# A change to a kernel

A Trainium2 kernel in raw Bass. Each change is traced through the code before it is run; then its result is given, and at the end why.

## The inputs

From the reference program:

~~~python
kernel_name = 'mk_seq_postln_d2_jaxref_r8_0048f4'
~~~

The reference program's inputs, by name, type and shape:

~~~text
L0_attn_x: float32 [2, 1024, 128]
L0_attn_w_q: float32 [128, 1024]
L0_attn_w_kv: float32 [128, 2048]
L0_attn_w_out: float32 [1024, 128]
L0_attn_b_out: float32 [128]
L0_attn_scale: float32 [1, 16, 1, 1]
L0_ffn_gate_w: float32 [8, 128]
L0_ffn_wg: float32 [8, 512, 128]
L0_ffn_wu: float32 [8, 512, 128]
L0_ffn_wd: float32 [8, 128, 512]
L1_attn_a_log: float32 [128, 16]
L1_attn_b: float32 [128, 16]
L1_attn_c: float32 [128, 16]
L1_attn_dt_w: float32 [128, 128]
L1_attn_dt_b: float32 [128]
L1_attn_conv_w: float32 [128, 1, 3]
L1_attn_conv_b: float32 [128]
L1_ffn_router_w: float32 [8, 128]
L1_ffn_w_fc: float32 [8, 512, 128]
L1_ffn_w_proj: float32 [8, 128, 512]
L1_ffn_shared_fc: float32 [512, 128]
L1_ffn_shared_proj: float32 [128, 512]
~~~

## The kernel

This version passes the check below. Parts that the changes do not touch are left out, as marked.

~~~python
import concourse.bass as bass
from concourse import mybir
from contextlib import ExitStack
F32 = mybir.dt.float32
F16 = mybir.dt.float16
BF16 = mybir.dt.bfloat16
U32 = mybir.dt.uint32
ALU = mybir.AluOpType
ACT = mybir.ActivationFunctionType
AX = mybir.AxisListType.X
P = 128
B, S, D = 2, 1024, 128
T = B * S
NT = T // P
H, DH = 16, 64
QKV = 3 * DH
E = 8
FF = 512
NC = FF // P
DS = 16
EPS = 1e-5
def high(ap):
    return ap.bitcast(BF16)
def wait(eng, sem, count):
    if not isinstance(count, int) or count > 0:
        eng.wait_ge(sem, count)
# ... lines 27 to 52 stand in the diff
    return TURN_AT[j]
def at_slot(place, s, n=PJ):
    return next((j for j in range(n) if place(j) == s), None)
def before(place, s, n=PJ):
    return sum(place(j) < s for j in range(n))
def turn_slot(u):
    return OUT_TURN_AT[u]
def out_slot(u):
    return OUT_AT[u]
def out_unit(s, place):
    for back in (0, 1):
        if (u := at_slot(place, s + 2 * SLOTS * back)) is not None:
            return back, u
    return None
def out_before(s, place):
    return before(place, s) + before(place, s + 2 * SLOTS) - PJ
# ... lines 69 to 77 left out
class Constants:
# ... lines 79 to 85 left out
    def sync(self, eng):
# ... lines 87 to 94 left out
        for b in range(B):
            eng.dma_start(t["xs"][b].rearrange("(j p) c -> p j c", p=P),
                          t["zero"][:, :].unsqueeze(1).to_broadcast([P, TILES, 2 * D])).then_inc(self.s_cleared, 16)
# ... lines 98 to 102 left out
    def gpsimd(self, eng):
# ... lines 104 to 110 left out
        eng.affine_select(out=t["tri16"][:, :], in_=t["ones16"][:, :], compare_op=ALU.is_gt, fill=0.0, base=0,
                          pattern=[[1, P]], channel_multiplier=-1).then_inc(self.s_made, 1)
        eng.wait_ge(self.s_made, 5)
        eng.tensor_scalar(t["starts"][:, :], t["iota"][:, 0:E], float(P), None, ALU.mult).then_inc(self.s_made, 1)
    def vector(self, eng):
        t, s_sum = self.t, self.s_sum
        eng.wait_ge(self.s_loaded, 16 * 9)
        eng.tensor_scalar(self.na[:, :], self.al[:, :], -1.0, None, ALU.mult).then_inc(s_sum, 1)
        eng.scalar_tensor_tensor(out=t["bc"][:, :], in0=self.bb[:, :], scalar=DT_RANGE, in1=self.cc[:, :], op0=ALU.mult,
                                 op1=ALU.mult).then_inc(s_sum, 1)
# ... lines 121 to 124 left out
        eng.tensor_tensor(self.na[:, :], self.mxa[:, :], self.ln[:, :], ALU.add).then_inc(s_sum, 1)
        eng.wait_ge(s_sum, 5)
        eng.tensor_scalar(t["A_step"][:, :], self.na[:, :], -DT_RANGE, None, ALU.mult).then_inc(s_sum, 1)
        eng.tensor_scalar(t["A_least"][:, :], self.na[:, :], -DT_MIN, None, ALU.mult).then_inc(s_sum, 1)
    def scalar(self, eng):
        eng.wait_ge(self.s_sum, 4)
        eng.activation(self.en[:, :], self.ab[:, :], ACT.Exp).then_inc(self.s_exp, 1)
        eng.wait_ge(self.s_exp, 1)
        eng.activation(self.ln[:, :], self.en[:, :], ACT.Ln, bias=1.0).then_inc(self.s_exp, 1)
def attention(nc, io, t):
    es = ExitStack()
    sem = Semaphores(nc, "at")
    def sb(name, shape, dt):
        return es.enter_context(nc.sbuf_tensor(name, shape, dt))
    def ps(name, shape, dt):
        return es.enter_context(nc.psum_tensor(name, shape, dt))
    with es:
        w_hi = sb("w_hi", [P, H * QKV], F16)
        w_lo = sb("w_lo", [P, H * QKV], F16)
        xT_hi = sb("xT_hi", [P, T], F16)
        xT_lo = sb("xT_lo", [P, T], F16)
        wo = sb("wo", [P, H // 2 * D], F32)
        esc = sb("esc", [P, H], F32)
        scl = sb("scl", [P, H], F32)
        cur_esc = sb("cur_esc", [P, 2], F32)
        cur_nesc = sb("cur_nesc", [P, 2], F32)
        raw = sb("raw", [P, 4, 4, QKV], F32)
        sq = sb("sq", [P, 2, 4, 2, DH], F32)
        ss = sb("ss", [P, 2, 4, 2], F32)
        rn = sb("rn", [P, 2, 4, 2], F32)
        nrm = sb("nrm", [P, 2, 4, 2, DH], F32)
        stk = sb("stk", [P, 4, 4, STK], F16)
        QK = sb("QK", [P, 2, 3, T], F16)
        V = sb("V", [P, 2, NT, VW], F16)
# ... lines 159 to 165 stand in the diff
        half = t["half"]
        bout = sb("bout", [P, D], F32)
        w_f32 = QK[:, 1, :, :].rearrange("p k t -> p (k t)").bitcast(F32)
        xT_f32 = Pr[:, 0:2, :, :].rearrange("p a b c -> p (a b c)")
        ss2 = sb("ss2", [P, 2, 4, 2], F32)
        wst = sb("wst", [P, 2 * FF], F32)
        SC = [ps(f"SC{i}", [P, KT, QW], F32) for i in range(2)]
        OP = [ps(f"OP{i}", [P, 512], F32) for i in range(2)]
        M0 = ps("M0", [P, 512], F32)
        M1 = ps("M1", [P, 512], F32)
# ... lines 176 to 179 left out
        s_w_high = sem("s_w_high")
        s_w_low = sem("s_w_low")
        s_x_high = sem("s_x_high")
        s_x_low = sem("s_x_low")
        s_scales = sem("s_scales")
        s_head_scale = sem("s_head_scale")
# ... lines 186 to 192 stand in the diff
        s_projected = sem("s_projected")
        s_raw_read = sem("s_raw_read")
# ... lines 195 to 201 stand in the diff
        s_v_low = sem("s_v_low")
        s_qk_high = sem("s_qk_high")
        s_k_copied = sem("s_k_copied")
# ... lines 205 to 211 stand in the diff
        s_out_added = sem("s_out_added")
        s_residual = sem("s_residual")
        s_half = sem("s_half")
        s_up_loaded = sem("s_up_loaded")
        s_up_high = sem("s_up_high")
        s_up_low = sem("s_up_low")
        s_ident = sem("s_ident")
        s_turned_read_vector = sem("s_turned_read_vector")
        s_turned_read_scalar = sem("s_turned_read_scalar")
        constants = Constants(nc, t, io, sb, sem)
        block = es.enter_context(nc.Block())
# ... lines 223 to 233 stand in the diff
                    constants(eng)
        def projection_bank(h, j):
            return OP[0] if isinstance(h, int) and h == 0 and j % 2 else M0
# ... lines 237 to 243 stand in the diff
            return not (isinstance(i, int) and 2 * i + s // SLOTS >= H - 1)
        def started(i, back):
            return not (isinstance(i, int) and i - back < 0)
        def exists(i, back):
            return started(i, back) and not (ended(i) and not back)
        @block.sync
        def _(eng):
            for c in range(WCH):
                eng.dma_start(w_f32[:, chunk(c)], io["wqkv"][:, chunk(c)]).then_inc(s_w_loaded[c], 16)
                if c == 0:
# ... lines 254 to 256 left out
                    eng.dma_start(scl[:, :], io["scale"].partition_broadcast(P)).then_inc(s_loaded["scl"], 16)
# ... lines 258 to 262 left out
                wait(eng, s_up_low, 2 * i)
                eng.dma_start(wst[:, :], io["up0"][:, bass.ds(2 * FF * i, 2 * FF)]).then_inc(s_up_loaded, 16)
            load(0)
            with eng.Fori(1, H // 2 - 1) as i:
                load(i)
            load(H // 2 - 1)
# ... lines 269 to 280 stand in the diff
                    tile = 2 * j + r
                    out = projection_bank(h, j)[:, QKV * r:QKV * r + QKV]
                    hi, lo = xT_hi[:, P * tile:P * tile + P], xT_lo[:, P * tile:P * tile + P]
                    wh, wl = w_hi[:, bass.ds(QKV * h, QKV)], w_lo[:, bass.ds(QKV * h, QKV)]
                    eng.matmul(out, hi, wh, start=True, stop=False)
                    eng.matmul(out, hi, wl, start=False, stop=False)
                    mm = eng.matmul(out, lo, wh, start=False, stop=True)
                mm.then_inc(s_projected, 1)
            def transposes(h, j):
                g = j // 2
                wait(eng, s_qk_high, 4 * h + g + 1)
                wait(eng, s_k_copied, 4 * h + g + 1)
                wait(eng, s_qk_low, 4 * h + g + 1)
                m1 = M1[:, :].bitcast(F16)
                for kind in range(3):
                    at = (0, 2 * DH, 3 * DH)[kind]
                    for r in range(2):
                        mm = eng.transpose(m1[:, (2 * kind + r) * P:(2 * kind + r + 1) * P],
                                           stk[:, g, 2 * (j % 2) + r, at:at + P], ident16[:, :])
                mm.then_inc(s_turned, 1)
            def scores(i, s):
                n, h, b = 32 * i + s, 2 * i + s // SLOTS, s // SLOTS
# ... lines 303 to 310 stand in the diff
                    rhs = QK[:, b, 0, bat * S + q * QW:bat * S + q * QW + QW]
                    out = SC[s % 2][:, kt, :]
                    eng.matmul(out, QK[:, b, 1, key:key + P], rhs, start=True, stop=False)
                    mm = eng.matmul(out, QK[:, b, 2, key:key + P], rhs, start=False, stop=True)
                mm.then_inc(s_scores, 1)
            def av(i, s):
# ... lines 317 to 335 stand in the diff
                                   start=first, stop=False, skip_group_check=True)
                        mm = eng.matmul(OP[u % 2][:, at:at + 65], lo, V[:, b, tile, 0:65],
                                        start=False, stop=last, skip_group_check=True)
                mm.then_inc(s_av_products, 1)
            def out_transposes(i, u):
                wait(eng, s_outputs, 16 * i + 8 + u + 1)
# ... lines 342 to 344 left out
            def out_product(i, u):
                wait(eng, s_out_turned_read, 8 * i + u + 1)
# ... lines 347 to 350 left out
            def slot(i, s):
                h, sh = 2 * i + s // SLOTS, s % SLOTS
                pj, tp = before(proj_slot, sh), before(tp_slot, sh)
                if not prepares(i, s):
                    pj, tp = (0, 0) if ended(i) or s >= SLOTS else (pj, tp)
                nh = H if not prepares(i, s) else h + 1
                if isinstance(i, int) and i == 0 and s == SLOTS:
                    eng.wait_ge(s_w_low, WCH)
                if not ended(i):
                    scores(i, s)
                if s >= LAG and not ended(i):
                    av(i, s - LAG)
                elif s < LAG and started(i, 1):
                    av(i - 1, s + 2 * SLOTS - LAG)
                if (x := out_unit(s, turn_slot)) and exists(i, x[0]):
                    m1_free(nh, tp, i, s)
                    out_transposes(i - x[0], x[1])
                if (x := out_unit(s, out_slot)) and exists(i, x[0]):
                    if ended(i):
# ... lines 370 to 376 stand in the diff
                        m0_free(h + 1, j, i, s)
                        proj(h + 1, j)
                    if (j := at_slot(tp_slot, sh)) is not None:
                        m1_free(h + 1, j, i, s)
                        transposes(h + 1, j)
            eng.wait_ge(s_w_low, 1)
            eng.wait_ge(s_ident, 4)
            for j in range(PJ):
                eng.wait_ge(s_x_low, j // (PJ // 2) + 1)
                wait(eng, s_squares, j - 1)
                proj(0, j)
            for j in range(PJ):
                m1_free(0, j, 0, 0)
# ... lines 390 to 394 left out
        def _(eng):
            def read_proj(h, hb, j):
                J, G, g, b = 8 * h + j, 4 * h + j // 2, j // 2, j // 2 % 2
                r = 2 * (j % 2)
                wait(eng, s_projected, J + 1)
                if j % 2 == 0:
                    wait(eng, s_normalized, G - 3)
                    wait(eng, s_v_low, G - 3)
                    wait(eng, s_square_sums, G - 1)
                m0 = projection_bank(h, j)[:, 0:2 * QKV].rearrange("p (r c) -> p r c", r=2)
                eng.activation(raw[:, g, r:r + 2, :], m0, ACT.Copy).then_inc(s_raw_read, 1)
                eng.activation(sq[:, b, r:r + 2, :, :], m0[:, :, 0:2 * DH].rearrange("p r (k d) -> p r k d", k=2),
                               ACT.Square).then_inc(s_squares, 1)
            def high_values(h, hb, g):
                wait(eng, s_raw_read, 8 * h + 2 * g + 2)
                wait(eng, s_av_products, SLOTS * (h - 1))
                eng.activation(V[:, hb, 4 * g:4 * g + 4, 0:DH], raw[:, g, :, 2 * DH:QKV], ACT.Copy).then_inc(
                    s_v_high, 1)
            def read_transposes(h, hb, j):
                wait(eng, s_turned, 8 * h + j + 1)
                eng.activation(QK[:, hb, :, 2 * P * j:2 * P * j + 2 * P],
                               M1[:, :].bitcast(F16)[:, 0:6 * P].rearrange("p (k c) -> p k c", k=3),
                               ACT.Copy).then_inc(s_turned_read_scalar, 1)
            def read_out_transposes(i, u):
# ... lines 419 to 438 stand in the diff
                    eng.wait_ge(s_w_low, WCH)
                if not ended(i):
# ... lines 441 to 451 stand in the diff
                    high_up(i, UP_HIGH_AT.index(s))
            def high_up(i, c):
                wait(eng, s_up_loaded, 16 * i + 16)
                eng.activation(t["w0h"][:, bass.ds(2 * FF * i + FF * c, FF)], wst[:, FF * c:FF * c + FF],
                               ACT.Copy).then_inc(s_up_high, 1)
# ... lines 457 to 465 stand in the diff
                eng.wait_ge(s_x_loaded[m], 16)
                eng.activation(xT_hi[:, cs], xT_f32[:, cs], ACT.Copy).then_inc(s_x_high, 1)
            eng.wait_ge(s_loaded["scl"], 16)
            eng.activation(esc[:, :], scl[:, :], ACT.Exp).then_inc(s_scales, 1)
            for j in range(PJ):
# ... lines 471 to 473 left out
            for c in range(1, WCH):
                eng.wait_ge(s_w_loaded[c], 16)
                eng.activation(w_hi[:, chunk(c)], w_f32[:, chunk(c)], ACT.Copy).then_inc(s_w_high, 1)
            for j in range(1, PJ, 2):
                read_transposes(0, 0, j)
            eng.wait_ge(s_x_low, 2)
            heads(eng, slot, constants.scalar)
        @block.vector
        def _(eng):
            def square_sums(h, hb, g):
                G, b = 4 * h + g, g % 2
# ... lines 485 to 491 stand in the diff
                wait(eng, s_inverse_norms, G + 1)
                wait(eng, s_raw_read, 8 * h + 2 * g + 2)
                wait(eng, s_qk_high, G - 1)
                wait(eng, s_qk_low, G - 1)
                qk = raw[:, g, :, 0:2 * DH].rearrange("p t (k d) -> p t k d", k=2)
                eng.tensor_tensor(nrm[:, b, :, :, :], qk, rn[:, b, :, :].unsqueeze(3).to_broadcast([P, 4, 2, DH]),
                                  ALU.mult).then_inc(s_normalized, 1)
            def high_parts(h, hb, g):
                G, b = 4 * h + g, g % 2
                wait(eng, s_normalized, G + 1)
                wait(eng, s_turned, 8 * (h - 1) + 2 * g + 2)
                out = stk[:, g, :, 0:4 * DH].rearrange("p t (k x) -> p t k x", k=2)[:, :, :, 0:DH]
# ... lines 504 to 511 stand in the diff
                                M1[:, 0:3 * P].bitcast(U32).rearrange("p (k c) -> p k c", k=3)).then_inc(
                                    s_turned_read_vector, 1)
            def low_probs(i, s):
# ... lines 515 to 522 stand in the diff
                eng.tensor_tensor(w_lo[:, chunk(c)], w_f32[:, chunk(c)], w_hi[:, chunk(c)],
                                  ALU.subtract).then_inc(s_w_low, 1)
            def start_residual():
# ... lines 526 to 562 stand in the diff
                        start_residual()
                if (x := out_unit(s, out_slot)) and exists(i, x[0]):
                    if isinstance(i, int) and i < 2:
                        eng.wait_ge(s_residual, 1)
                    add_out(i - x[0], x[1])
                if prepares(i, s):
# ... lines 569 to 577 stand in the diff
                wait(eng, s_up_high, 2 * i + c + 1)
                at = bass.ds(2 * FF * i + FF * c, FF)
                eng.tensor_tensor(t["w0l"][:, at], wst[:, FF * c:FF * c + FF], t["w0h"][:, at],
                                  ALU.subtract).then_inc(s_up_low, 1)
            eng.memset(V[:, :, :, DH:DH + 1], 1.0).then_inc(s_ones, 1)
# ... lines 583 to 585 left out
            for m in range(2):
                cs = slice(S * m, S * m + S)
                eng.wait_ge(s_x_high, m + 1)
                eng.tensor_tensor(xT_lo[:, cs], xT_f32[:, cs], xT_hi[:, cs], ALU.subtract).then_inc(s_x_low, 1)
            eng.wait_ge(s_scales, 1)
            head_scale(0, 0)
            square_sums(0, 0, 0)
            for g in range(4):
                if g < 3:
                    square_sums(0, 0, g + 1)
                normalize(0, 0, g)
                high_parts(0, 0, g)
                copy_keys(0, 0, g)
                if g:
                    low_weights(g)
                    read_transposes(0, 0, 2 * (g - 1))
            read_transposes(0, 0, 6)
# ... lines 603 to 623 stand in the diff
                                      s_outputs, 1)
            def inverse_norms(h, hb, g):
                G, b = 4 * h + g, g % 2
# ... lines 627 to 637 stand in the diff
                wait(eng, s_v_high, G + 1)
                v = V[:, hb, 4 * g:4 * g + 4, :]
                eng.tensor_tensor(v[:, :, DH + 1:2 * DH + 1], raw[:, g, :, 2 * DH:QKV], v[:, :, 0:DH],
                                  ALU.subtract).then_inc(s_v_low, 1)
            def low_parts(h, hb, g):
                G, b = 4 * h + g, g % 2
                wait(eng, s_qk_high, G + 1)
                both = stk[:, g, :, 0:4 * DH].rearrange("p t (k x) -> p t k x", k=2)
# ... lines 646 to 660 stand in the diff
                    if s >= 4 and not ended(i):
                        divide(i, s - 4)
                    elif s < 4 and started(i, 1):
                        divide(i - 1, s + 2 * SLOTS - 4)
            for m in (t["ident16"], t["ident32"]):
                eng.memset(m[:, :], 0.0).then_inc(s_ident, 1)
            eng.memset(half[:, :], -0.5).then_inc(s_half, 1)
# ... lines 668 to 673 left out
            inverse_norms(0, 0, 0)
            for g in range(4):
                if g < 3:
                    inverse_norms(0, 0, g + 1)
# ... lines 678 to 702 left out
def sorted_before(u):
    return sum(sorted_tile(v) is not None for v in range(u))
# ... lines 705 to 709 left out
def shared_before(u):
    return sum(shared_tile(v) is not None for v in range(u))
def chunk_tiles(c):
    return slice(CHUNK * c, min(CHUNK * c + CHUNK, TILES))
def mixtures(nc, io, t, out):
    es = ExitStack()
    sem = Semaphores(nc, "mx")
    with es:
        def sb(name, shape, dt):
            return es.enter_context(nc.sbuf_tensor(name, shape, dt))
# ... lines 720 to 765 left out
        (s_stats, s_mv, s_ve, s_rstd, s_nmr, s_rows, s_turned, s_xT, s_xl, s_state_added) = (
# ... lines 767 to 792 left out
        def _(eng):
            def load(ph, c):
                J = TILES * ph
# ... lines 796 to 800 left out
            def store(ph, j):
                J = TILES * ph + j
                eng.wait_ge(s_down_read, J + 1)
                eng.dma_start(ys[ph % 2][P * j:P * j + P, :], yb[:, J % YR, :]).then_inc(s_y_stored[J % YR], 16)
            def store_out(b):
                n = 6 + b
                rows = out[b].rearrange("(t p) d -> p t d", p=P)
                for h in range(2):
                    eng.wait_ge(s_rows, TB * n + 4 * h + 4)
                    at = TB * b + 4 * h
                    eng.dma_start(rows[:, 4 * h:4 * h + 4, :], x[:, at:at + 4, :]).then_inc(s_out, 16)
# ... lines 812 to 834 left out
        def _(eng):
            def turn(l, b):
                n = 2 * l + b
                for h in range(2):
# ... lines 839 to 841 left out
                    elif l == 2:
# ... lines 843 to 845 left out
                    elif n:
# ... lines 847 to 850 left out
                    mm.then_inc(s_turned, 1)
# ... lines 852 to 858 left out
            def ranks(ph):
# ... lines 860 to 862 left out
                at = route_bank(ph)[:, TB * E:TB * E + (TB + 1) * E]
                n = (TB + 1) * E
                eng.matmul(at, t["tri16"][:, :], mask, start=True, stop=False, skip_group_check=True)
                for k in range(1, TB + 1):
                    mm = eng.matmul(at[:, E * k:n], t["ones16"][:, :], mask[:, 0:n - E * k], start=False, stop=k == TB,
                                    skip_group_check=True)
                mm.then_inc(s_ranks, 1)
            def sorted_turn(u):
                ph, j = sorted_tile(u)
                J = TILES * ph + j
# ... lines 873 to 893 left out
            def up_products(u):
# ... lines 895 to 899 left out
                else:
# ... lines 901 to 904 left out
                    xh, xlo = high(xT[:, cols])[:, 1::2], xl[:, cols]
# ... lines 906 to 910 left out
                for c in range(NC):
                    o = AB[u % 2][:, P * c:P * c + P]
                    at = bass.ds((2 - l) * first + P * c, P)
                    eng.matmul(o, wh[:, at], xh, start=True, stop=False)
                    eng.matmul(o, wh[:, at], xlo, start=False, stop=False)
                    mm = eng.matmul(o, wl[:, at], xh, start=False, stop=True)
                mm.then_inc(s_gate_products, 1)
                if l == 0:
                    wait(eng, s_hidden, u - 1)
                    for c in range(NC):
                        o = UB[u % 2][:, P * c:P * c + P]
                        at = bass.ds(2 * first + FF + P * c, P)
                        eng.matmul(o, wh[:, at], xh, start=True, stop=False)
                        eng.matmul(o, wh[:, at], xlo, start=False, stop=False)
                        mm = eng.matmul(o, wl[:, at], xh, start=False, stop=True)
# ... lines 926 to 1005 left out
        def _(eng):
            def rows(l, b):
                n = 2 * l + b
                for k in range(TB):
                    eng.wait_ge(s_nmr, 2 * n + k // 4 + 1)
                    xk = x[:, TB * b + k, :]
                    eng.activation(xk, xk, ACT.Identity, bias=nmr[:, b, k:k + 1], scale=rstd[:, b, k:k + 1]).then_inc(
                        s_rows, 1)
            def read(l, b):
                n = 2 * l + b
                for h in range(2):
                    eng.wait_ge(s_turned, 2 * n + h + 1)
                    at = b * S + 512 * h
                    eng.activation(xT[:, at:at + 512], turn_bank(l, b, h)[:, :], ACT.Copy).then_inc(s_xT, 1)
            def split_high(ph):
                l, b = ph // 2, ph % 2
                eng.wait_ge(s_rows, TB * (4 * l + b) + TB)
                eng.activation(split[:, b, :, 0:D], x[:, TB * b:TB * b + TB, :], ACT.Copy).then_inc(s_split_high, 1)
            def weights(ph):
                b = ph % 2
                eng.wait_ge(s_differences, ph + 1)
                eng.activation(ex[:, b, :], df[:, b, :], ACT.Exp).then_inc(s_exp, 1)
            def w1_high(e):
                eng.wait_ge(s_w1_loaded, 16)
                eng.activation(w1h[:, FF * e:FF * e + FF], stage[:, FF * e:FF * e + FF], ACT.Copy).then_inc(s_w1_high, 1)
            def sorted_read(u):
                J = sorted_before(u)
# ... lines 1033 to 1035 left out
                eng.activation(xgT[:, u % HR, :, :].rearrange("p m s -> p (m s)"), XB[:, :].bitcast(F16)[:, 0:2 * P],
                               ACT.Copy).then_inc(s_sorted_read, 1)
# ... lines 1038 to 1047 left out
            def down_read(u):
                J = sorted_before(u)
                eng.wait_ge(s_down_products, u + 1)
                wait(eng, s_y_stored[J % YR], 16 * (J // YR))
                eng.activation(yb[:, J % YR, :], DB[:, 0:D], ACT.Copy).then_inc(s_down_read, 1)
            def sigmoids(b):
                wait(eng, s_decays, DS * b)
                for h in range(2):
                    eng.wait_ge(s_step_products, 2 * b + h + 1)
                    eng.activation(sg[:, 512 * h:512 * h + 512], turn_bank(1, b, h)[:, :], ACT.Sigmoid,
                                   bias=t["dtb"][:, 0:1]).then_inc(s_sigmoids, 1)
            def decays(b, n):
# ... lines 1060 to 1062 left out
                eng.activation(ea[:, N % NEA, :], sg, ACT.Exp, bias=t["A_least"][:, n:n + 1],
                               scale=t["A_step"][:, n:n + 1]).then_inc(s_decays, 1)
# ... lines 1065 to 1121 left out
        def _(eng):
            def statistics(l, b, halves=range(2)):
                n = 2 * l + b
                for h in halves:
# ... lines 1126 to 1136 left out
                    eng.tensor_scalar(ve[:, b, 4 * h:4 * h + 4], mv[:, b, 4 * h:4 * h + 4, 1], EPS, None,
                                      ALU.add).then_inc(s_ve, 1)
            def shifts(l, b, halves=range(2)):
                n = 2 * l + b
                for h in halves:
                    hs = slice(4 * h, 4 * h + 4)
                    eng.wait_ge(s_rstd, 2 * n + h + 1)
                    eng.scalar_tensor_tensor(out=nmr[:, b, hs], in0=mv[:, b, hs, 0], scalar=-1.0, in1=rstd[:, b, hs],
                                             op0=ALU.mult, op1=ALU.mult).then_inc(s_nmr, 1)
            def split_low(ph):
                b = ph % 2
                eng.wait_ge(s_split_high, ph + 1)
                eng.tensor_tensor(split[:, b, :, D:2 * D], x[:, TB * b:TB * b + TB, :], split[:, b, :, 0:D],
                                  ALU.subtract).then_inc(s_split_low, 1)
            def choose(ph):
# ... lines 1152 to 1157 left out
                eng.tensor_tensor(df[:, b, :], mx[:, b, :, 1], mx[:, b, :, 0], ALU.subtract).then_inc(s_differences, 1)
# ... lines 1159 to 1164 left out
                iota = t["iota"][:, 0:E].unsqueeze(1).unsqueeze(1).to_broadcast([P, 2, TB, E])
                eng.tensor_tensor(hot[:, :, :, :], iota,
                                  ixf[:, b, :, :].unsqueeze(3).to_broadcast([P, 2, TB, E]),
                                  ALU.is_equal).then_inc(s_one_hot, 1)
                eng.wait_ge(s_one_hot, ph + 1)
                eng.tensor_tensor(t["mask"][:, b, 0:TB * E].rearrange("p (k e) -> p k e", e=E), hot[:, 0, :, :],
                                  hot[:, 1, :, :], ALU.add).then_inc(s_mask, 1)
            def probabilities(ph):
                b = ph % 2
                eng.wait_ge(s_exp, ph + 1)
                eng.tensor_scalar(e1[:, b, :], ex[:, b, :], 1.0, None, ALU.add).then_inc(s_denominator, 1)
                eng.wait_ge(s_denominator, ph + 1)
                eng.reciprocal(pk[:, b, 0, :], e1[:, b, :]).then_inc(s_first_weight, 1)
                eng.wait_ge(s_first_weight, ph + 1)
                eng.tensor_tensor(pk[:, b, 1, :], ex[:, b, :], pk[:, b, 0, :], ALU.mult).then_inc(s_second_weight, 1)
            def place(ph):
# ... lines 1181 to 1185 left out
                eng.tensor_tensor(over[:, :, :], count.unsqueeze(2).to_broadcast([P, E, E]),
                                  t["starts"][:, :].unsqueeze(1).to_broadcast([P, E, E]), ALU.is_gt).then_inc(s_over, 1)
                eng.wait_ge(s_over, ph + 1)
                eng.tensor_reduce(tiles[:, :], over[:, :, :], AX, ALU.add).then_inc(s_tile_counts, 1)
                eng.wait_ge(s_tile_counts, ph + 1)
                eng.tensor_tensor_scan(cum[:, :], t["ones"][:, :], tiles[:, :], 0.0, ALU.mult,
                                       ALU.add).then_inc(s_tile_ends, 1)
                eng.wait_ge(s_tile_ends, ph + 1)
                eng.tensor_tensor(base[:, :], cum[:, :], tiles[:, :], ALU.subtract).then_inc(s_bases, 1)
                eng.wait_ge(s_bases, ph + 1)
                eng.scalar_tensor_tensor(out=pos[:, :, :], in0=base[:, :].unsqueeze(1).to_broadcast([P, TB, E]),
                                         scalar=float(P), in1=rank, op0=ALU.mult, op1=ALU.add).then_inc(s_positions, 1)
                eng.wait_ge(s_positions, ph + 1)
                eng.tensor_tensor(prod[:, :, :, :], hot[:, :, :, :],
                                  pos[:, :, :].unsqueeze(1).to_broadcast([P, 2, TB, E]), ALU.mult).then_inc(
                                      s_products, 1)
                eng.wait_ge(s_products, ph + 1)
                eng.tensor_reduce(slot_values[:, :, :], prod[:, :, :, :], AX, ALU.add).then_inc(s_slot_values, 1)
                eng.wait_ge(s_slot_values, ph + 1)
                eng.tensor_copy(slots[:, b, :, :], slot_values[:, :, :]).then_inc(s_slots, 1)
                eng.tensor_tensor(past[:, :, :], cum[0:1, :].unsqueeze(1).to_broadcast([1, TILES, E]),
                                  t["iota"][0:1, 0:TILES].unsqueeze(2).to_broadcast([1, TILES, E]),
                                  ALU.is_le).then_inc(s_past, 1)
                eng.wait_ge(s_past, ph + 1)
                eng.tensor_reduce(owner[:, :], past[:, :, :], AX, ALU.add).then_inc(s_owners, 1)
                eng.wait_ge(s_owners, ph + 1)
                eng.tensor_scalar(at_w[:, b, :], owner[:, :], float(E - 1), float(FF), ALU.min,
                                  ALU.mult).then_inc(s_weight_offsets, 1)
            def w1_low(e):
                eng.wait_ge(s_w1_high, e + 1)
                es_ = slice(FF * e, FF * e + FF)
                eng.tensor_tensor(w1l[:, es_], stage[:, es_], w1h[:, es_], ALU.subtract).then_inc(s_w1_low, 1)
            def diagonal(n):
                eng.tensor_scalar(diag[:, n, :], t["ident32"][:, :], t["bc"][:, n:n + 1], None, ALU.mult).then_inc(
                    s_diag, 1)
            def hidden(u):
# ... lines 1222 to 1224 left out
                eng.tensor_tensor(hid[:, u % HR, :], act[:, u % 2, :], UB[u % 2][:, :], ALU.mult).then_inc(s_hidden, 1)
            def add_shared(u):
# ... lines 1227 to 1229 left out
                eng.tensor_tensor(xk, xk, DB[:, 0:D], ALU.add).then_inc(s_shared_added, 1)
            def combine(ph, h):
# ... lines 1232 to 1235 left out
                for k in range(2):
                    for i in range(4 * h, 4 * h + 4):
# ... lines 1238 to 1240 left out
                        eng.scalar_tensor_tensor(out=xi, in0=yg[:, k, i, :], scalar=pk[:, b, k, i:i + 1], in1=xi,
                                                 op0=ALU.mult, op1=ALU.add).then_inc(s_combined, 1)
# ... lines 1243 to 1246 left out
            def add_states(b):
                wait(eng, s_state_products, DS * b + DS)
                for h in range(2):
                    at = TB * b + 4 * h
                    eng.tensor_tensor(x[:, at:at + 4, :], x[:, at:at + 4, :],
                                      YB[h][:, :].rearrange("p (r c) -> p r c", r=4), ALU.add).then_inc(
                                          s_state_added, 1)
            def low(b):
                for h in range(2):
                    eng.wait_ge(s_xT, 2 * (4 + b) + h + 1)
                    at = slice(b * S + 512 * h, b * S + 512 * h + 512)
                    eng.tensor_tensor(xl[:, at], xT[:, at], high(xT[:, at])[:, 1::2], ALU.subtract).then_inc(s_xl, 1)
            def convolve(b):
                xs = xT[:, b * S:b * S + S]
                eng.wait_ge(s_xT, 2 * (2 + b) + 2)
                eng.tensor_scalar(xf, xs, t["cvw"][:, 1:2], t["cvb"][:, 0:1], ALU.mult, ALU.add).then_inc(
                    s_convolved, 1)
                eng.wait_ge(s_convolved, 3 * b + 1)
                eng.scalar_tensor_tensor(out=xf[:, 1:S], in0=xs[:, 0:S - 1], scalar=t["cvw"][:, 0:1], in1=xf[:, 1:S],
                                         op0=ALU.mult, op1=ALU.add).then_inc(s_convolved, 1)
                eng.wait_ge(s_convolved, 3 * b + 2)
                eng.scalar_tensor_tensor(out=xf[:, 0:S - 1], in0=xs[:, 1:S], scalar=t["cvw"][:, 2:3],
                                         in1=xf[:, 0:S - 1], op0=ALU.mult, op1=ALU.add).then_inc(s_convolved, 1)
            def step_inputs(b):
# ... lines 1271 to 1273 left out
                eng.scalar_tensor_tensor(out=us, in0=sg, scalar=DT_MIN / DT_RANGE, in1=xf, op0=ALU.add,
                                         op1=ALU.mult).then_inc(s_step_inputs, 1)
            def scan(b, n):
# ... lines 1277 to 1280 left out
                eng.tensor_tensor_scan(st[:, N % HR, :], ea[:, N % NEA, :], us, 0.0, ALU.mult, ALU.add).then_inc(
# ... lines 1282 to 1294 left out
            for u in range(SHARED_0):
# ... lines 1296 to 1298 left out
                elif u < E + 1 + DS // 2:
# ... lines 1300 to 1345 left out
        def _(eng):
            def inverse_deviations(l, b):
                n = 2 * l + b
                for h in range(2):
                    hs = slice(4 * h, 4 * h + 4)
                    eng.wait_ge(s_ve, 2 * n + h + 1)
                    eng.tensor_tensor(rstd[:, b, hs], ve[:, b, hs], t["half"][:, 0:1].to_broadcast([P, 4]),
                                      ALU.pow).then_inc(s_rstd, 1)
            def scatter(ph, first=None):
# ... lines 1355 to 1357 left out
                for k in range(2):
                    for i in range(TB):
                        if first is not None:
# ... lines 1361 to 1364 left out
            def gather(ph, first=None):
# ... lines 1366 to 1369 left out
                for m in range(2 * TB):
                    h, k, i = m // TB, m % TB // 4, m // TB * 4 + m % 4
                    if first is not None:
# ... lines 1373 to 1394 left out
def program(nc, io, out):
    ctx = ExitStack()
    with ctx:
        def sb(name, shape, dt):
            return ctx.enter_context(nc.sbuf_tensor(name, shape, dt))
        t = {
# ... lines 1401 to 1407 left out
            "half": sb("half", [P, 1], F32),
# ... lines 1409 to 1428 left out
def layout(inputs):
# ... lines 1430 to 1432 left out
    wq = a["L0_attn_w_q"].reshape(D, H, DH)
    wkv = a["L0_attn_w_kv"].reshape(D, 2, H, DH)
# ... lines 1435 to 1440 left out
    named = {
        "x": x,
        "xT": x.T,
        "wqkv": np.concatenate([wq, wkv[:, 0], wkv[:, 1]], axis=2).reshape(D, H * QKV),
        "wout": a["L0_attn_w_out"].reshape(H // 2, P, D).transpose(1, 0, 2).reshape(P, H // 2 * D),
        "b_out": a["L0_attn_b_out"],
        "scale": a["L0_attn_scale"].reshape(H),
# ... lines 1448 to 1473 left out
~~~

## The check

Each version is built for the chip and then run in the instruction-level simulator with its race detector on. The run must end, and the outputs must be finite and agree with the reference within bounds. A version can fail by a data race, a semaphore race, a deadlock, NaN or inf, wrong values, a read of memory that it has not written, or a refusal by the build. The simulator fills memory that was never written with NaN and refuses most reads of bytes that still belong to an earlier tile. The race detector takes semaphore waits and drains, with what follows from them, as order. Queue order serves between TensorE's matmuls and transposes, except in the row-tile case below; on another engine it does not order a compute instruction's write after an earlier compute instruction's read, whatever the distance. It also counts as data races, when nothing orders them, two engines on one PSUM bank and 32-partition quadrant, reads included; two matmuls from different row tiles of one tiling mode into one bank and quadrant; and two Pool instructions in which different Q7 cores both read or both write the same 16 partitions, the cores being counted from each operand's start partition. A wait on an engine's compute instruction covers its earlier compute instructions. Most reads of SBUF or PSUM bytes last written under another tensor's name are refused, padding included.

## Change 1, to the kernel above

~~~diff
--- before.py
+++ after.py
@@ -27,26 +27,23 @@
 SLOTS = 16
 QW = 256
 KT = 4
-PB = 4
-LAG = 2
+PB = 5
+LAG = 3
 PJ = 8
 VW = 130
 STK = 5 * DH
 WCH = 4
 TAIL = 32
 RESIDUAL_AT = 14
-POOL_LO = (9, 13)
 GROUP_AT = (0, 3, 5, 7)
-SUM_AT = (1, 4, 6, 10)
-NORM_AT = (3, 6, 9, 11)
-TURN_AT = (6, 7, 9, 10, 11, 12, 13, 14)
-OUT_TURN_AT = (31, 32, 33, 34, 35, 36, 37, 40)
-OUT_AT = (42, 43, 45, 46, 58, 59, 61, 63)
+SUM_AT = (1, 4, 6, 8)
+VALUE_AT = (1, 4, 9, 15)
+NORM_AT = (4, 6, 8, 10)
+TURN_AT = (6, 8, 9, 10, 11, 12, 13, 14)
+OUT_TURN_AT = (24, 26, 31, 33, 35, 36, 38, 40)
+OUT_AT = (41, 43, 44, 46, 57, 58, 60, 61)
 UP_HIGH_AT = (18, 26)
 UP_LOW_AT = (20, 28)
-def low_count(i, s, pool):
-    mine = [k for k in range(SLOTS) if (k in POOL_LO) == pool]
-    return 2 * len(mine) * i + s // SLOTS * len(mine) + sum(k <= s % SLOTS for k in mine)
 def proj_slot(j):
     return GROUP_AT[j // 2] + j % 2
 def tp_slot(j):
@@ -159,7 +156,6 @@
         Pr = sb("Pr", [P, PB, KT, QW], F32)
         Pl = sb("Pl", [P, PB, KT, QW], F16)
         rden = sb("rden", [P, 4, 2], F32)
-        Or = sb("Or", [P, 4, 258], F32)
         osum = sb("osum", [P, 2, 2, DH], F32)
         Ob = sb("Ob", [P, NT, 2 * DH], F32)
         OT = sb("OT", [P, PJ, 2, P], F32)
@@ -186,7 +182,6 @@
         s_scores = sem("s_scores")
         s_exps = sem("s_exps")
         s_low_probs = sem("s_low_probs")
-        s_low_probs_pool = sem("s_low_probs_pool")
         s_av_products = sem("s_av_products")
         s_av_read = sem("s_av_read")
         s_inverse_sums = sem("s_inverse_sums")
@@ -195,7 +190,6 @@
         s_squares = sem("s_squares")
         s_square_sums = sem("s_square_sums")
         s_clamped = sem("s_clamped")
-        s_powers = sem("s_powers")
         s_inverse_norms = sem("s_inverse_norms")
         s_normalized = sem("s_normalized")
         s_v_high = sem("s_v_high")
@@ -205,7 +199,6 @@
         s_qk_low = sem("s_qk_low")
         s_turned = sem("s_turned")
         s_outputs = sem("s_outputs")
-        s_output_sums = sem("s_output_sums")
         s_out_turned = sem("s_out_turned")
         s_out_turned_read = sem("s_out_turned_read")
         s_out_product = sem("s_out_product")
@@ -223,11 +216,9 @@
         def heads(eng, emit, constants=None):
             for s in range(2 * SLOTS):
                 emit(0, s)
-            with eng.Fori(1, H // 2 - 1) as i:
+            for i in range(1, H // 2):
                 for s in range(2 * SLOTS):
                     emit(i, s)
-            for s in range(2 * SLOTS):
-                emit(H // 2 - 1, s)
             for s in range(TAIL):
                 emit(H // 2, s)
                 if s == SLOTS // 2 and constants:
@@ -237,7 +228,7 @@
         def chunk(c):
             return slice(c * H * QKV // WCH, (c + 1) * H * QKV // WCH)
         def out_bank(i, u):
-            return SC[0][:, 0, :] if isinstance(i, int) and i == H // 2 - 1 and u % 2 else M0[:, 0:2 * P]
+            return SC[0][:, 0, :] if isinstance(i, int) and i == H // 2 - 1 and u % 2 else M0[:, 2 * P * (u % 2):2 * P * (u % 2) + 2 * P]
         def ended(i):
             return isinstance(i, int) and i == H // 2
         def prepares(i, s):
@@ -269,12 +260,12 @@
         @block.tensor
         def _(eng):
             ident16, ident32 = t["ident16"], t["ident32"]
-            def m0_free(h, j, i, s):
+            def m0_free(h, j, i, s, halves=2):
                 wait(eng, s_squares, 8 * h + j)
-                wait(eng, s_out_added, 8 * i + out_before(s, out_slot))
+                wait(eng, s_out_added, 8 * i + out_before(s, out_slot) - 2 + halves)
             def m1_free(h, j, i, s):
-                wait(eng, s_turned_read_vector, 4 * h + (j + 1) // 2)
-                wait(eng, s_turned_read_scalar, 4 * h + j // 2)
+                wait(eng, s_turned_read_vector, 4 if h else (j + 1) // 2)
+                wait(eng, s_turned_read_scalar, 8 * h - 4 + j if h else j // 2)
                 wait(eng, s_out_turned_read, 8 * i + out_before(s, turn_slot))
             def proj(h, j):
                 for r in range(2):
@@ -303,8 +294,8 @@
                 s %= SLOTS
                 bat, q, kh = s // 8, s % 8 // 2, s % 2
                 if s == 0:
-                    wait(eng, s_turned_read_vector, 4 * h + 4)
-                    wait(eng, s_turned_read_scalar, 4 * h + 4)
+                    wait(eng, s_turned_read_vector, 4)
+                    wait(eng, s_turned_read_scalar, 8 * h + 4)
                 wait(eng, s_exps, n - 1)
                 for kt in range(KT):
                     key = bat * S + (kh * KT + kt) * P
@@ -317,19 +308,19 @@
                 n, h, b = 32 * i + s, 2 * i + s // SLOTS, s // SLOTS
                 s %= SLOTS
                 bat, kh, u = s // 8, s % 2, s // 2
-                pool = s in POOL_LO
-                wait(eng, s_low_probs_pool if pool else s_low_probs, low_count(i, s + SLOTS * b, pool))
+                wait(eng, s_low_probs, n + 1)
                 if s == 0:
                     wait(eng, s_v_high, 4 * h + 4)
                     wait(eng, s_v_low, 4 * h + 4)
                 if kh == 0:
+                    wait(eng, s_inverse_sums, 16 * i + 8 * b + u - 1)
                     wait(eng, s_av_read, 16 * i + 8 * b + u - 1)
                 for kt in range(KT):
                     tile = bat * 8 + kh * KT + kt
                     for r in range(2):
-                        hi = high(Pr[:, s % PB, kt, P * r:P * r + P])[:, 1::2]
-                        lo = Pl[:, s % PB, kt, P * r:P * r + P]
-                        at = 129 * r
+                        hi = high(Pr[:, n % PB, kt, P * r:P * r + P])[:, 1::2]
+                        lo = Pl[:, n % PB, kt, P * r:P * r + P]
+                        at = VW * r
                         first = kh == 0 and kt == 0 and r == 0
                         last = kh == 1 and kt == KT - 1 and r == 1
                         eng.matmul(OP[u % 2][:, at:at + 129], hi, V[:, b, tile, 0:129],
@@ -370,7 +361,7 @@
                         wait(eng, s_exps, 2 * SLOTS * (H // 2))
                         wait(eng, s_out_added, 8 * i + out_before(s, out_slot) - 1)
                     else:
-                        m0_free(nh, pj, i, s)
+                        m0_free(nh, pj, i, s, 1)
                     out_product(i - x[0], x[1])
                 if prepares(i, s):
                     if (j := at_slot(proj_slot, sh)) is not None:
@@ -419,20 +410,15 @@
                 wait(eng, s_out_turned, 8 * i + u + 1)
                 eng.activation(OT[:, u, :, :], M1[:, 0:2 * P].rearrange("p (r c) -> p r c", r=2), ACT.Copy).then_inc(
                     s_out_turned_read, 1)
-            def read_out(i, s):
-                b, u = s // SLOTS, s % SLOTS // 2
-                m = 16 * i + 8 * b + u
-                wait(eng, s_av_products, 2 * m + 2)
-                wait(eng, s_outputs, m - 3)
-                eng.activation(Or[:, u % 4, :], OP[u % 2][:, 0:258], ACT.Copy).then_inc(s_av_read, 1)
             def exps(i, s):
                 n, b = 32 * i + s, s // SLOTS
                 if s % SLOTS == 0:
                     wait(eng, s_head_scale, 4 * i + 2 * b + 2)
                 wait(eng, s_scores, n + 1)
                 wait(eng, s_av_products, n - PB + 1)
-                eng.activation(Pr[:, s % PB, :, :], SC[s % 2][:, :, :], ACT.Exp,
-                               bias=cur_nesc[:, b:b + 1]).then_inc(s_exps, 1)
+                eng.activation(Pr[:, n % PB, :, :], SC[s % 2][:, :, :], ACT.Exp,
+                               bias=cur_nesc[:, b:b + 1],
+                               scale=cur_esc[:, b:b + 1]).then_inc(s_exps, 1)
             def slot(i, s):
                 h, sh = 2 * i + s // SLOTS, s % SLOTS
                 if isinstance(i, int) and i == 0 and s == TURN_AT[0]:
@@ -441,11 +427,6 @@
                     exps(i, s)
                 if (x := out_unit(s, turn_slot)) and exists(i, x[0]):
                     read_out_transposes(i - x[0], x[1])
-                if s % 2 == 0:
-                    if s >= 4 and not ended(i):
-                        read_out(i, s - 4)
-                    elif s < 4 and started(i, 1):
-                        read_out(i - 1, s + 2 * SLOTS - 4)
                 if prepares(i, s):
                     prepare(h + 1, (s // SLOTS + 1) % 2, sh)
                 if s in UP_HIGH_AT and not ended(i):
@@ -457,9 +438,9 @@
             def prepare(h, hb, s):
                 if (j := at_slot(proj_slot, s)) is not None:
                     read_proj(h, hb, j)
-                if (g := at_slot(SUM_AT.__getitem__, s, 4)) is not None:
+                if (g := at_slot(VALUE_AT.__getitem__, s, 4)) is not None:
                     high_values(h, hb, g)
-                if (j := at_slot(tp_slot, s)) is not None and j % 2:
+                if (j := at_slot(tp_slot, s)) is not None:
                     read_transposes(h, hb, j)
             for m in range(2):
                 cs = slice(S * m, S * m + S)
@@ -485,7 +466,7 @@
                 wait(eng, s_squares, 8 * h + 2 * g + 2)
                 eng.tensor_reduce(ss[:, b, :, :], sq[:, b, :, :, :], AX, ALU.add).then_inc(s_square_sums, 1)
                 wait(eng, s_square_sums, G + 1)
-                wait(eng, s_powers, G - 1)
+                wait(eng, s_inverse_norms, G - 1)
                 eng.tensor_scalar(ss2[:, b, :, :], ss[:, b, :, :], 1e-24, None, ALU.max).then_inc(s_clamped, 1)
             def normalize(h, hb, g):
                 G, b = 4 * h + g, g % 2
@@ -504,8 +485,8 @@
                 eng.tensor_copy(out, nrm[:, b, :, :, :]).then_inc(s_qk_high, 1)
             def copy_keys(h, hb, g):
                 G, b = 4 * h + g, g % 2
-                wait(eng, s_qk_high, G + 1)
-                eng.tensor_copy(stk[:, g, :, 4 * DH:5 * DH], stk[:, g, :, 2 * DH:3 * DH]).then_inc(s_k_copied, 1)
+                wait(eng, s_turned, 8 * (h - 1) + 2 * g + 2)
+                eng.tensor_copy(stk[:, g, :, 4 * DH:5 * DH], nrm[:, b, :, 1, :]).then_inc(s_k_copied, 1)
             def read_transposes(h, hb, j):
                 wait(eng, s_turned, 8 * h + j + 1)
                 eng.tensor_copy(QK[:, hb, :, 2 * P * j:2 * P * j + 2 * P].bitcast(U32),
@@ -515,8 +496,8 @@
                 n = 32 * i + s
                 wait(eng, s_exps, n + 1)
                 wait(eng, s_av_products, n - PB + 1)
-                pr = Pr[:, s % PB, :, :].rearrange("p a b -> p (a b)")
-                eng.tensor_tensor(Pl[:, s % PB, :, :].rearrange("p a b -> p (a b)"), pr, high(pr)[:, 1::2],
+                pr = Pr[:, n % PB, :, :].rearrange("p a b -> p (a b)")
+                eng.tensor_tensor(Pl[:, n % PB, :, :].rearrange("p a b -> p (a b)"), pr, high(pr)[:, 1::2],
                                   ALU.subtract).then_inc(s_low_probs, 1)
             def low_weights(c):
                 eng.wait_ge(s_w_high, c + 1)
@@ -526,37 +507,36 @@
                 eng.wait_ge(s_loaded["x"], 32)
                 eng.tensor_tensor(t["x"][:, :, :], t["x"][:, :, :],
                                   bout[:, :].unsqueeze(1).to_broadcast([P, NT, D]), ALU.add).then_inc(s_residual, 1)
-            def inverse_sums(i, s):
+            def read_out(i, s):
                 b, u = s // SLOTS, s % SLOTS // 2
                 m = 16 * i + 8 * b + u
-                wait(eng, s_av_read, m + 1)
-                wait(eng, s_outputs, m - 3)
-                eng.reciprocal(rden[:, u % 4, :], Or[:, u % 4, DH:DH + 130:129]).then_inc(s_inverse_sums, 1)
+                wait(eng, s_av_products, 2 * m + 2)
+                wait(eng, s_outputs, m - 1)
+                eng.reciprocal(rden[:, u % 4, :], OP[u % 2][:, DH:DH + VW + 1:VW]).then_inc(s_inverse_sums, 1)
+                parts = OP[u % 2][:, 0:2 * VW].rearrange("p (r k c) -> p r c k", r=2, k=2)[:, :, 0:DH, :]
+                eng.tensor_reduce(osum[:, u % 2, :, :], parts, AX, ALU.add).then_inc(s_av_read, 1)
             def add_out(i, u):
                 wait(eng, s_out_product, 8 * i + u + 1)
                 acc = t["x"][:, 2 * u:2 * u + 2, :]
                 eng.tensor_tensor(acc, acc, out_bank(i, u).rearrange("p (r c) -> p r c", r=2),
                                   ALU.add).then_inc(s_out_added, 1)
             def head_scale(b, h):
-                wait(eng, s_inverse_norms, 4 * (h - 1))
                 wait(eng, s_exps, SLOTS * (h - 1))
                 eng.tensor_copy(cur_esc[:, b:b + 1], esc[:, bass.ds(h, 1)]).then_inc(s_head_scale, 1)
                 eng.tensor_scalar(cur_nesc[:, b:b + 1], esc[:, bass.ds(h, 1)], -1.0, None, ALU.mult).then_inc(
                     s_head_scale, 1)
             def prepare(h, hb, s):
-                if (j := at_slot(tp_slot, s)) is not None and j % 2 == 0:
-                    read_transposes(h, hb, j)
                 if s == 0:
                     head_scale(hb, h)
-                if (g := at_slot(SUM_AT.__getitem__, s, 4)) is not None:
-                    square_sums(h, hb, g)
                 if (g := at_slot(NORM_AT.__getitem__, s, 4)) is not None:
                     normalize(h, hb, g)
                     high_parts(h, hb, g)
                     copy_keys(h, hb, g)
+                if (g := at_slot(SUM_AT.__getitem__, s, 4)) is not None:
+                    square_sums(h, hb, g)
             def slot(i, s):
                 h, sh = 2 * i + s // SLOTS, s % SLOTS
-                if not ended(i) and sh not in POOL_LO:
+                if not ended(i):
                     low_probs(i, s)
                 if isinstance(i, int) and i == 0:
                     if s == RESIDUAL_AT:
@@ -569,9 +549,9 @@
                     prepare(h + 1, (s // SLOTS + 1) % 2, sh)
                 if s % 2 == 0:
                     if s >= 4 and not ended(i):
-                        inverse_sums(i, s - 4)
+                        read_out(i, s - 4)
                     elif s < 4 and started(i, 1):
-                        inverse_sums(i - 1, s + 2 * SLOTS - 4)
+                        read_out(i - 1, s + 2 * SLOTS - 4)
                 if s in UP_LOW_AT and not ended(i):
                     low_up(i, UP_LOW_AT.index(s))
             def low_up(i, c):
@@ -603,21 +583,10 @@
             heads(eng, slot, constants.vector)
         @block.gpsimd
         def _(eng):
-            def low_probs(i, s):
-                n = 32 * i + s
-                wait(eng, s_exps, n + 1)
-                wait(eng, s_av_products, n - PB + 1)
-                pr = Pr[:, s % PB, :, :].rearrange("p a b -> p (a b)")
-                eng.tensor_tensor(Pl[:, s % PB, :, :].rearrange("p a b -> p (a b)"), pr, high(pr)[:, 1::2],
-                                  ALU.subtract).then_inc(s_low_probs_pool, 1)
             def divide(i, s):
                 b, u = s // SLOTS, s % SLOTS // 2
                 m = 16 * i + 8 * b + u
                 wait(eng, s_av_read, m + 1)
-                o = Or[:, u % 4, :].rearrange("p (r c) -> p r c", r=2)
-                eng.tensor_tensor(osum[:, u % 2, :, :], o[:, :, 0:DH], o[:, :, DH + 1:], ALU.add).then_inc(
-                    s_output_sums, 1)
-                wait(eng, s_output_sums, m + 1)
                 wait(eng, s_inverse_sums, m + 1)
                 eng.tensor_tensor(Ob[:, 2 * u:2 * u + 2, DH * b:DH * b + DH], osum[:, u % 2, :, :],
                                   rden[:, u % 4, :].unsqueeze(2).to_broadcast([P, 2, DH]), ALU.mult).then_inc(
@@ -627,11 +596,7 @@
                 wait(eng, s_clamped, G + 1)
                 wait(eng, s_normalized, G - 1)
                 eng.tensor_tensor(rn[:, b, :, :], ss2[:, b, :, :],
-                                  half[:, 0:1].unsqueeze(2).to_broadcast([P, 4, 2]), ALU.pow).then_inc(s_powers, 1)
-                wait(eng, s_powers, G + 1)
-                wait(eng, s_head_scale, 2 * h + 1)
-                eng.tensor_tensor(rn[:, b, :, 0], rn[:, b, :, 0],
-                                  cur_esc[:, hb:hb + 1].to_broadcast([P, 4]), ALU.mult).then_inc(s_inverse_norms, 1)
+                                  half[:, 0:1].unsqueeze(2).to_broadcast([P, 4, 2]), ALU.pow).then_inc(s_inverse_norms, 1)
             def low_values(h, hb, g):
                 G, b = 4 * h + g, g % 2
                 wait(eng, s_raw_read, 8 * h + 2 * g + 2)
@@ -646,15 +611,14 @@
                 eng.tensor_tensor(both[:, :, :, DH:2 * DH], nrm[:, b, :, :, :], both[:, :, :, 0:DH],
                                   ALU.subtract).then_inc(s_qk_low, 1)
             def prepare(h, hb, s):
-                if (g := at_slot(SUM_AT.__getitem__, s, 4)) is not None:
-                    inverse_norms(h, hb, g)
+                if (g := at_slot(VALUE_AT.__getitem__, s, 4)) is not None:
                     low_values(h, hb, g)
                 if (g := at_slot(NORM_AT.__getitem__, s, 4)) is not None:
                     low_parts(h, hb, g)
+                if (g := at_slot(SUM_AT.__getitem__, s, 4)) is not None:
+                    inverse_norms(h, hb, g)
             def slot(i, s):
                 h, sh = 2 * i + s // SLOTS, s % SLOTS
-                if not ended(i) and sh in POOL_LO:
-                    low_probs(i, s)
                 if prepares(i, s):
                     prepare(h + 1, (s // SLOTS + 1) % 2, sh)
                 if s % 2 == 0:
~~~

### Trace

1. The diff hunk by hunk.
   - Constants: PB 4→5, LAG 2→3, POOL_LO and low_count removed, VALUE_AT added, slot tables moved.
   - `Or` and three semaphores (`s_low_probs_pool`, `s_powers`, `s_output_sums`) removed.
   - `heads`: the hardware loop becomes a Python loop over i = 1..7.
   - `out_bank`: M0 columns are now picked by `u % 2`.
   - `m0_free` takes `halves`, and `out_product`'s caller passes 1. `m1_free` and `scores` get new counts.
   - `av`: one low-probs semaphore, `n % PB`, row offset VW, and an extra wait on `s_inverse_sums`.
   - Scalar: `read_out` dropped, `scale=cur_esc` on Exp, all later transposes read here.
   - Vector: `read_out` reads OP directly, `copy_keys` reads `nrm`, `head_scale` loses a wait, `prepare` is reordered.
   - Pool: `low_probs`, the osum add and the norm scaling are removed.

2. Ring indices. Is Pr or Pl slot reuse safe at PB = 5? `wait(eng, s_av_products, n - PB + 1)` gives n-4 at n, so the product of n-5, the former user of slot n % 5, is complete. At n = 5 the count is 1; at n = 255 it is 251. `av` waits `s_low_probs, n + 1`, and low_probs itself waits on exps n. Both the high and low operands are thus ready, and every use has the same `n % PB`. Closed by these waits.

3. OP layout. Offsets are 0 and VW = 130, and each hi product writes 129 columns: 0..128 and 130..258. The reduce views 0..259 as (r, k, 65) and takes c < 64: columns 0..63, 65..128, 130..193, 195..258. The unwritten columns 129 and 259 are not taken. The reciprocal slice `DH:DH + VW + 1:VW` gives 64 and 194, the ones columns. Total 260 fp32 fits the 512-column bank. Each Vector instruction has one PSUM input, as the Trainium skill requires on its PSUM page.

4. OP, osum and rden reuse. `av` for a new unit waits both read semaphores at 16i+8b+u-1, which covers unit u-2 in the same OP bank. `read_out` waits `s_outputs, m - 1`, so the divide of m-2, the last reader of that `osum[u % 2]`, is finished; rden has four slots. `divide` waits both producers. Closed.

5. Transposes. Vector reads only head 0's j = 0, 2, 4, 6, four increments. Scalar reads four in head 0 and eight per later head, so 4 + 8h through head h. `scores` waits 4 and 8h+4; `m1_free` waits 8h-4+j. The counts agree.

6. Scaling. The esc factor leaves rn and enters as `scale=cur_esc[:, b:b+1]` with bias -esc, the same product. `head_scale` writes column b after `s_exps` reaches 16(h-1), so the exps of head h-2 have finished reading it. Removing the `s_inverse_norms` wait is harmless, since Pool no longer reads cur_esc. `copy_keys` converts nrm to fp16 just as `high_parts` does, under the same `s_turned` wait and after a wait for normalisation in `high_parts`.

7. Could the new slots deadlock? At slot 1 of head h-1, Scalar's `high_values` waits for 16(h-1) products, which PE reaches at slot 2. PE there needs exps of slot 0, already issued, and proj's square from slot 0, ahead of `high_values` on Scalar. Group 0 norms run: sums at 1, inverse norms at Pool 1, normalise at 4, transposes at 6. For group 3: sums 8, normalise 10, transposes 13. No cycle appears in the printed lines.

8. M0. `ps("M0", [P, 512], F32)` is 2 KiB per partition, exactly one bank. Unit 0 now writes columns 0..255 and unit 1 columns 256..511, so both lie in one bank and all four quadrants. Does the new wait keep PE and Vector apart there? Before the change it was 8i + out_before. Now `- 2 + halves` with halves = 1 lets one earlier unit remain unadded.

9. Run at i = 1, s = 9: `out_unit` finds 9 + 32 = 41, unit 0, so PE issues out_product(0, 0) into columns 0..255. Vector's slot 9 issues add_out(0, 0), reading those columns after `s_out_product` reaches 1. At s = 11, 11 + 32 = 43 is unit 1. out_before(11) = 0 + 1 - 8 = -7, so the wait is 8 - 7 - 2 + 1 = 0, and `wait` emits nothing for a count of 0. PE may write columns 256..511 of M0 while Vector is still reading columns 0..255.

10. Does another wait order add_out(0, 0) before that product?
    - av at PE slot 11 is for slot 8 and waits on low_probs of slot 8, ahead of Vector's slot 9 work. It is odd numbered with kh = 0, u = 4, and waits on read_out for unit 2, issued by Vector at slot 8.
    - The transposes of PE slots 9 and 10 are j = 2 and 3, group 1, waiting on Vector's slot 6 and Pool's low parts of slot 6.
    - scores at slot 11 waits on exps of slot 9, which depends on PE products and not on Vector's add_out.
    - proj, which keeps halves = 2, has slots 0, 1, 3..8, none between 9 and 11.
    - out_transposes: slots 33, 35, 36, 38, 40 fold to 1, 3, 4, 6, 8, so none sits at 9..11.
    The `s_squares` wait in `m0_free` covers Scalar's proj reads only. Nothing covers the Vector read.

11. The same holds at 43→44 and 57→58, with the count always one short, in every later pair. The Trainium skill's PSUM page says collisions go by bank and 32-partition quadrant, not by address: a TensorE write beside a Vector read of disjoint columns still collides. Disjoint halves therefore give no protection. The left-out body of `out_product` shows only an `s_out_turned_read` wait, on Scalar's copies, whose own waits are for PE transposes.

12. Space: Pr and Pl grow 4096 + 2048 bytes per partition and Or frees 4128, net about 2 KiB; the total cannot be formed. The remaining rewrites close. The fault met is the M0 half-bank double buffering, present from i = 1 on and unordered on any schedule, so the detector should report a PSUM bank conflict between TensorE and Vector.

Verdict before the run: it fails with a data race (chance of passing: 5 in 100).

### Result

The version failed with a data race.

~~~text
PsumBankConflict: PSUM bank conflict (core 0): Activation READ(M1) and the earlier PE WRITE(M1) both use PSUM bank 7, partitions 0-31, and nothing orders them: the earlier instruction is PE instruction #806 and engine Activation is only synchronized with PE instructions through #794.
Prior Instruction I-1099 :  PE Matmult out=[dt.float16@M1_set+640:[[1024, 128], [1, 128]]] in=[dt.float16@ident16_set:[[128, 128], [1, 128]], dt.float16@stk_set+1152:[[5120, 128], [1, 128]]] start_tensor_calc=True stop_tensor_calc=True is_transpose=True tile_size=(128, 128) tile_position=(0, 0)  update:S[s_turned_at]++1
Current Instruction I-10521 : ACT Activation wait:S[s_out_turned_at]>=1 out=[dt.float32@OT_set:[[2048, 128], [1, 256]]] in=[dt.float32@M1_set:[[512, 128], [1, 256]], 0, 1, 0] func=ActivationFunctionType.Copy  update:S[s_out_turned_read_at]++1
~~~

## Trying a fix

Activation's `read_out_transposes(0, 0)` waits for `s_out_turned` 1 and reads M1. The PE write at `M1_set+640`, from `stk_set+1152`, is the last of `transposes(2, 1)`. Slot 24 holds both: `OUT_TURN_AT[0]` is 24 and `TURN_AT[1]` is 8. PE runs `out_transposes`, six products of `proj(2, 7)` and six transposes: #794 + 12 = #806. Before those, `m1_free` counts with `out_before(24, turn_slot)` = 0, which excludes the slot's own unit. The new `OUT_TURN_AT` and `TURN_AT` set this off; slots 26, 38 and 40 collide too. The wait must include the current slot, so `s + 1` in this call cures all four. Steps 8 to 11 hold separately: `halves` = 1 leaves M0's bank unordered, so `out_product` needs the full count.

~~~diff
--- before.py
+++ after.py
@@ -362,5 +362,5 @@
                         wait(eng, s_out_added, 8 * i + out_before(s, out_slot) - 1)
                     else:
-                        m0_free(nh, pj, i, s, 1)
+                        m0_free(nh, pj, i, s)
                     out_product(i - x[0], x[1])
                 if prepares(i, s):
@@ -369,5 +369,5 @@
                         proj(h + 1, j)
                     if (j := at_slot(tp_slot, sh)) is not None:
-                        m1_free(h + 1, j, i, s)
+                        m1_free(h + 1, j, i, s + 1)
                         transposes(h + 1, j)
             eng.wait_ge(s_w_low, 1)
~~~

At slot 24 the count becomes 1, so PE waits for Scalar's copy, which Scalar issues before that slot's `read_transposes`; no cycle arises. At i = 0, slot 6 the count is -1 and no wait is made. `out_product` now waits for every earlier `add_out`, each in an earlier Vector slot. `copy_keys` reading `nrm` is covered through `square_sums` and `s_inverse_norms`. A left-out line or the numerics of the new scaling could still hide a fault, but most counts close. Chance of passing: 82 in 100.

The patched version passed the check.

The run confirms the M1 cure; M0's count went in with it, so no run tested that hunk alone, and the patched version was not run on a chip. Both order conflicting accesses, and M0's full count gives up the overlap of its halves. The try's "waits for every earlier `add_out`" holds only up to i = 7: at i = 8 `out_product` keeps its own count, which is one short. The cause's "Steps 8 to 11 hold" is too broad: in step 10, slot 8 is not "odd numbered", and step 11's "every later pair" fails. `proj`'s `m0_free` also omits its own slot; no slots meet there yet.

## Why change 1 failed

The message and the Trainium skill's PSUM page agree: two engines on one bank and quadrant collide. Before the change the out slots folded to 15, 0 to 5 and 8, and TURN_AT lacked those, so no slot was shared. M0 falls under the same rule, where the full count had kept order. A chip could be harmed where PE runs ahead of the read, since the transposes also overwrite fp32 columns 0 to 383, which include the 256 to be read.

The trace in hindsight. The outcome was reached by another cause: steps 8 to 11 decided on M0, while the run stopped at M1.

Step 5, "The counts agree", missed that `m1_free`'s third count is one short at a shared slot. Step 10 listed folds 6 and 8 but did not compare them with TURN_AT, and its "odd numbered" is false: slot 8 is even. Step 11's "every later pair" is false at i = 8, where odd units use SC[0]. It is also false for 46→57 and for 61→41 of the next i: `av` at s = 25 and at s = 9 has already waited for `low_probs` of slots 22 and 6, which Vector issues after the adds of units 3 and 7. Step 12, "The fault met is the M0", is false, and so is its "The remaining rewrites close", since the moved M1 slots do not.

The M0 count of 0 at i = 1, s = 11 recounts correctly. That race is likely, but no run showed it. The patched version has the full count there and keeps the two column halves. Step 11 also leaned on the left-out body of `out_product`. Step 7's question is answered for the patched version, which ran to its end.

To carry over. When slot tables move, fold each out slot modulo SLOTS and compare it with the slots of every other writer of the same PSUM bank. Where two share a slot, check that the later writer's wait counts the earlier one's unit.
